# A change to a kernel

A Trainium2 kernel in raw Bass. Each change is traced through the code before it is run; then its result is given, and at the end why.

## The inputs

From the reference program:

~~~python
kernel_name = 'mk_gps_d1_gnn_r8_7035f7'
~~~

The reference program's inputs, by name, type and shape:

~~~text
x: float32 [6250, 256]
src: int32 [100000]
dst: int32 [100000]
edge_type_8: int32 [100000]
L0_gnn_bases: float32 [2, 30, 256, 256]
L0_gnn_coeffs: float32 [2, 8, 30]
L0_gnn_self_loops: float32 [2, 256, 256]
L0_mix_wq: float32 [256, 256]
L0_mix_bq: float32 [256]
L0_mix_wk: float32 [256, 256]
L0_mix_bk: float32 [256]
L0_mix_wv: float32 [256, 256]
L0_mix_bv: float32 [256]
L0_mix_wo: float32 [256, 256]
L0_mix_bo: float32 [256]
L0_ffn_router_w: float32 [32, 256]
L0_ffn_router_b: float32 [32]
L0_ffn_W1: float32 [32, 256, 64]
L0_ffn_b1: float32 [32, 64]
L0_ffn_W2: float32 [32, 64, 256]
L0_ffn_b2: float32 [32, 256]
~~~

## The kernel

This version passes the check below. Parts that the changes do not touch are left out, as marked.

~~~python
from contextlib import ExitStack
import numpy as np
import concourse.bass as bass
from concourse import mybir
F32 = mybir.dt.float32
F32R = mybir.dt.float32r
BF16 = mybir.dt.bfloat16
I32 = mybir.dt.int32
ALU = mybir.AluOpType
ACT = mybir.ActivationFunctionType
AX = mybir.AxisListType
ds = bass.ds
P = 128
N, D = 6250, 256
NB = -(-N // P)
NP = NB * P
LAST = N - (NB - 1) * P
H2 = D // P
NE = 100000
# ... lines 20 to 26 stand in the diff
RG = 16
FREE = 2
HALF = 2
ROW = D + 4
SKIP = 1 << 20
XS, XG = 16, 4
WARM = 116
HD = 32
E, HID = 32, 64
# ... lines 36 to 39 left out
def take(eng, sem, n=1):
    eng.wait_ge(sem, n)
    eng.sem_inc(sem, -n)
class Scope:
    def __init__(self, nc, ctx, tag):
        self.nc, self.ctx, self.tag = nc, ctx, tag
    def sb(self, name, shape, dt=F32):
        return self.ctx.enter_context(self.nc.sbuf_tensor(f"{self.tag}_{name}", shape, dt))
    def ps(self, name, shape, dt=F32):
        return self.ctx.enter_context(self.nc.psum_tensor(f"{self.tag}_{name}", shape, dt))
    def sem(self, name):
        return self.nc.alloc_semaphore(f"{self.tag}_{name}")
def blocks_in_twos(eng, step):
    step(0, 0, False)
    with eng.Fori(0, NB // 2) as i:
        step(i * 2 + 1, 1, True)
        step(i * 2 + 2, 0, True)
class Shared:
    def __init__(self, nc, ctx):
        s = Scope(nc, ctx, "g")
        self.xT = s.sb("xT", [P, H2, NP])
        self.dst = s.sb("dst", [P, NTP])
        self.idx = s.sb("idx", [P, NTP], I32)
# ... lines 63 to 68 left out
        self.dinv = s.sb("dinv", [P, NB])
        self.kvn = s.sb("kvn", [P, H2, P + P // HD])
        self.dve_own, self.scattered = s.sem("dve_own"), s.sem("scattered")
# ... lines 72 to 93 stand in the diff
    PIECE = 2048
# ... lines 95 to 102 stand in the diff
        s = Scope(nc, ctx, "pre")
        xs = s.sb("xs", [P, NB, D])
        st = s.sb("st", [P, G, 6])
# ... lines 106 to 115 stand in the diff
        bf = s.sb("bf", [P, 1])
        bi = s.sb("bi", [P, 1], I32)
        iti = s.sb("iti", [P, P], I32)
        bni = s.sb("bni", [P, NB + 1], I32)
        uio = s.sb("uio", [1, NG - RG], I32)
        ush = s.sb("ush", [1, NG - RG], I32)
        idi = s.sb("idi", [P, P], I32)
# ... lines 123 to 164 stand in the diff
                    eng.wait_ge(w_ps, 4 * (n - BUF + 1))
# ... lines 166 to 177 stand in the diff
        def _(eng):
            eng.memset(cf[:, :, :], 0.0).then_inc(cf_zero, 1)
            eng.memset(xs[:, NB - 1, :], 0.0).then_inc(x_pad, 1)
            eng.iota(idi[:, :], [[-1, P]], base=0, channel_multiplier=1).then_inc(io, 1)
            eng.iota(iti[:, :], [[1, P]], base=0, channel_multiplier=0).then_inc(io, 1)
# ... lines 183 to 188 stand in the diff
            eng.dma_start(dl[:, :], a["dst"][P - 1:P, :].to_broadcast([P, NTP])).then_inc(e_in, 16)
            eng.wait_ge(bi_ok, 1)
# ... lines 191 to 195 left out
        def _(eng):
            V = nc.vector
# ... lines 198 to 213 stand in the diff
                    ins = V.tensor_scalar(xs[:, c * G + j, :], xs[:, c * G + j, :], mv[:, c % 2, j, 0:1],
                                          sd[:, c % 2, 1, j:j + 1], ALU.subtract, ALU.mult)
                ins.then_inc(xn_ok, 1)
            def low_part(b):
                eng.wait_ge(high_ok, b + 1)
                if b >= 2:
                    eng.wait_ge(chunk_ok, NC * (b - 1))
                V.tensor_tensor(low[:, b % 2, :, :], g.xT[:, :, b * P:(b + 1) * P], high[:, b % 2, :, :],
                                ALU.subtract).then_inc(low_ok, 1)
# ... lines 223 to 229 stand in the diff
                seq(V.tensor_reduce(bf[:, :], before[:, :], AX.X, ALU.add))
                V.tensor_copy(bi[:, :], bf[:, :]).then_inc(bi_ok, 1)
                seq(V.tensor_scalar(ush[:, :], dl[0:1, TPG - 1:(NG - RG) * TPG:TPG], 7, None, ALU.logical_shift_right))
# ... lines 233 to 235 left out
            V.tensor_scalar(g.ident[:, :], idi[:, :], 0.0, None, ALU.is_equal).then_inc(const_ok, 1)
            V.memset(g.zero[:, :], 0.0)
# ... lines 238 to 252 stand in the diff
            def turn(b):
                if b % G == 0:
                    eng.wait_ge(xn_ok, b // G + 1)
                if b >= 4 and b % 2 == 0:
                    eng.wait_ge(xT_ok, b // 2 - 1)
                for h in range(H2):
                    mm = nc.tensor.transpose(pT[:, b % 4, h * P:(h + 1) * P], xs[:, b, h * P:(h + 1) * P],
                                             g.ident[:, :])
                if b % 2 or b == NB - 1:
                    mm.then_inc(xT_ps, 1)
            def weights(n):
                eng.wait_ge(bs_in[n % BUF], 64 * (n // BUF + 1))
                for q in range(4):
                    i = 4 * n + q
                    if i >= 2:
                        eng.wait_ge(w_sb, i - 1)
                    nc.tensor.matmul(psum[0:4 * R, 6 + i % 2, :], cf[:, n // NPC, :], bs[:, n % BUF, q * 512:(q + 1) * 512],
                                     start=True, stop=True).then_inc(w_ps, 1)
            def multiply(b):
# ... lines 272 to 278 stand in the diff
                            mm = nc.tensor.matmul(psum[:, n, 0:hi - lo], x[i][:, h, :], w[j][:, h, lo:hi],
# ... lines 280 to 296 stand in the diff
                eng.wait_ge(var_ok, c + 1)
                nc.scalar.activation(sd[:, c % 2, 0, :], mv[:, c % 2, :, 1], ACT.Sqrt, bias=eps[:, :]).then_inc(std_ok, 1)
            def turned(b):
                n = min(2, NB - b)
                eng.wait_ge(xT_ps, b // 2 + 1)
                nc.scalar.copy(g.xT[:, :, b * P:(b + n) * P].rearrange("p h (k n) -> p k h n", k=n),
                               pT[:, b % 4:b % 4 + n, :].rearrange("p k (h n) -> p k h n", h=H2)).then_inc(xT_ok, 1)
            def weights(n):
                if n >= 2:
                    eng.wait_ge(w_out[n % 2], 16 * (n // 2))
                for q in range(4):
                    i = 4 * n + q
                    eng.wait_ge(w_ps, i + 1)
                    nc.scalar.copy(wst[:, n % 2, q * 512:(q + 1) * 512], psum[0:4 * R, 6 + i % 2, :]).then_inc(w_sb, 1)
                eng.wait_ge(w_sb, 4 * n + 4)
# ... lines 312 to 317 stand in the diff
                    eng.wait_ge(stored[b % 2], 16 * (b // 2))
                for n, (lo, hi) in enumerate(CH):
                    eng.wait_ge(chunk_ok, NC * b + n + 1)
# ... lines 321 to 346 stand in the diff
class Aggregate:
    def __init__(self, nc, s, g, l):
# ... lines 349 to 353 left out
        self.pagg = s.ps("pagg", [P, 2, 512])
        sems = g.agg_sems
        self.pairs = s.sem("pairs")
        self.groups_in, self.gate, self.ring_ok = sems["groups_in"], sems["gate"], sems["ring_ok"]
        self.landed = [s.sem(f"landed{j}") for j in range(RG)]
        self.agg_ok, self.agg_free = sems["agg_ok"], sems["agg_free"]
# ... lines 360 to 364 left out
    def count(self, eng, between=None):
        for q in range(NG):
            eng.wait_ge(self.landed[q % RG], 16 * sum(min(TPG, NT - p * TPG) for p in range(q % RG, q + 1, RG)))
            eng.sem_inc(self.groups_in, 1)
            if between:
                between(q)
    def gather(self, eng):
        for q in range(NG):
            if q >= RG and q % FREE == 0:
                last = eng.value_load(self.g.reuse[0:1, q + FREE - 1 - RG:q + FREE - RG], min_val=2, max_val=NG + NB)
                eng.wait_ge(self.pairs, last)
                eng.sem_inc(self.gate, 1)
            for t in range(min(TPG, NT - q * TPG)):
                at = q * TPG + t
# ... lines 379 to 381 left out
    def begin(self, eng):
        eng.sem_inc(self.agg_free, 2)
        for h in range(HALF):
            eng.sem_inc(self.oh_free[h], 1)
# ... lines 386 to 403 left out
    def sum(self, eng, b, k):
        nc, g, pagg, n = self.nc, self.g, self.pagg, TPG // HALF
# ... lines 406 to 408 left out
        with eng.Fori(q0, q1 + 1) as q:
            eng.wait_ge(self.groups_in, q + 1)
            for h in range(HALF):
                take(eng, self.oh_ok[h])
                for i in range(n):
                    t = h * n + i
                    mm = nc.tensor.matmul(pagg[:, k, 0:self.width], self.oh[:, h, i, :],
                                          self.ring[:, ds(q & (RG - 1), 1), t, 0:self.width].rearrange("p o n -> p (o n)"),
                                          start=False, stop=False, skip_group_check=True)
                    if t == 0:
                        mm.then_inc(self.pairs, 1)
                    elif i == n - 1:
                        mm.then_inc(self.oh_free[h], 1)
# ... lines 422 to 438 stand in the diff
        bkv = s.sb("bkv", [P, 2 * D])
        cut = s.sb("cut", [P, 2, H2, P])
# ... lines 441 to 445 left out
        mask = s.sb("mask", [P, P])
# ... lines 447 to 452 stand in the diff
        wr_in, kv_in, zrow_ok, zeroed = (s.sem(n) for n in ("wr_in", "kv_in", "zrow_ok", "zeroed"))
        xn_ok, xT_ps, high_ok, low_ok, split_ok = (s.sem(n) for n in ("xn_ok", "xT_ps", "high_ok", "low_ok", "split_ok"))
# ... lines 455 to 461 stand in the diff
        mat = lambda name: a[name].rearrange("(h p) d -> p h d", p=P)
        block = ctx.enter_context(nc.Block())
        @block.sync
        def _(eng):
            ZT = MAXT // XS
            def zeros(q):
                if q % 12 == 6 and q // 12 < XS:
# ... lines 469 to 475 stand in the diff
            eng.dma_start(bkv[:, D:2 * D], row("L0_mix_bv")).then_inc(kv_in, 16)
# ... lines 477 to 483 stand in the diff
            agg.gather(eng)
        @block.vector
        def _(eng):
            V = nc.vector
            def seq(ins):
                ins.then_inc(dve_own, 1)
                take(eng, dve_own)
            def low_part():
                take(eng, high_ok)
                V.tensor_tensor(low[:, :, :], pT[:, 0:D].rearrange("p (h n) -> p h n", h=H2), high[:, :, :],
                                ALU.subtract).then_inc(low_ok, 1)
            def keys(k):
                take(eng, er_ok)
                V.scalar_tensor_tensor(out=kf[:, k, :], in0=ke[:, k, :], scalar=1.0, in1=kr[:, k, :],
                                       op0=ALU.min, op1=ALU.add).then_inc(kf_ok, 1)
            def finish(b, k):
# ... lines 500 to 508 stand in the diff
                take(eng, p_ok)
                V.tensor_tensor(kt[:, k, :], pk[:, 0:D], bkv[:, 0:D], ALU.add).then_inc(kt_ok, 1)
                V.tensor_tensor(vb[:, k, :, 0:P], pk[:, D:2 * D].rearrange("p (h n) -> p h n", h=H2),
                                bkv[:, D:2 * D].rearrange("p (h n) -> p h n", h=H2), ALU.add).then_inc(p_free, 1)
            def step(b, k, prev):
                agg.onehots(eng, b, seq)
                if prev:
                    low_part()
                    keys(1 - k)
                finish(b, k)
                front(k)
            eng.sem_inc(p_free, 1)
            agg.begin(eng)
            V.memset(zrow[:, :], 0.0).then_inc(zrow_ok, 1)
            eng.wait_ge(zrow_ok, 1)
            V.memset(zrow[:, D:D + 1].bitcast(I32), SKIP).then_inc(zrow_ok, 1)
# ... lines 525 to 529 left out
            for h in range(H2):
# ... lines 531 to 537 stand in the diff
            agg.end(eng)
            eng.wait_ge(kv_done, 1)
            for h in range(H2):
                V.tensor_tensor(g.kvn[:, h, 0:P], pkv[:, h * D:h * D + P], mask[:, :], ALU.mult)
                ins = V.tensor_copy(ksum[:, h:h + 1], pkv[:, h * D + P:h * D + P + 1])
            seq(ins)
            for h in range(H2):
                ins = V.tensor_scalar(g.kvn[:, h, P:], mask[:, 0:P:HD], ksum[:, h:h + 1], None, ALU.mult)
# ... lines 546 to 553 stand in the diff
                mm.then_inc(p_ok, 1)
            def outer(k, last=False):
                take(eng, kf_ok)
                n = LAST if last else P
                for h in range(H2):
                    mm = nc.tensor.matmul(pkv[:, h * D:h * D + P + 2], kf[0:n, k, h * P:(h + 1) * P], vb[0:n, k, h, :],
                                          start=False, stop=(last and h == H2 - 1), skip_group_check=True)
                if last:
                    mm.then_inc(kv_done, 1)
            def multiply():
                take(eng, low_ok)
                x, w = (high, low), (whigh, wlow)
                for n in range(2 * W):
                    take(eng, chunk_free)
                    for h in range(H2):
                        for i, j in ((0, 0), (0, 1), (1, 0)):
                            mm = nc.tensor.matmul(pm[:, n % W, 0:CW], x[i][:, h, :], w[j][:, h, n * CW:(n + 1) * CW],
# ... lines 571 to 576 stand in the diff
                    outer(1 - k)
                    multiply()
                take(eng, xn_ok)
                for h in range(H2):
# ... lines 581 to 587 stand in the diff
            outer((NB - 1) % 2, last=True)
            multiply()
# ... lines 590 to 598 stand in the diff
                    take(eng, chunk_ok)
                    ins = nc.scalar.copy(rows[:, k, n * CW:(n + 1) * CW], pm[:, n % W, 0:CW])
                    ins.then_inc(chunk_free if n < 2 * W - 1 else rows_ok, 1)
# ... lines 602 to 613 stand in the diff
                nc.scalar.activation(ke[:, k, :], kt[:, k, :], ACT.Exp)
                nc.scalar.activation(kr[:, k, :], kt[:, k, :], ACT.Relu).then_inc(er_ok, 1)
# ... lines 616 to 637 stand in the diff
        rw = s.sb("rw", [P, H2, E])
# ... lines 639 to 642 left out
        wo = s.sb("wo", [P, H2, D])
        bo = s.sb("bo", [P, D])
        bq = s.sb("bq", [P, H2])
        cut = s.sb("cut", [P, H2, P])
# ... lines 647 to 649 left out
        pT = s.ps("pT", [P, 2 * H2, P])
        pq = s.ps("pq", [P, 512])
        pnd = s.ps("pnd", [P, 2, 512])
# ... lines 653 to 659 stand in the diff
        mat = lambda name: a[name].rearrange("(h p) d -> p h d", p=P)
        block = ctx.enter_context(nc.Block())
        def steps(eng, step):
# ... lines 663 to 667 left out
            for n in range(4 + (NB - 10) // 2 * 2, END + 1):
                step(n, n % 2, lambda lag, n=n: 0 <= n + lag < NB)
        @block.sync
        def _(eng):
# ... lines 672 to 677 stand in the diff
        @block.gpsimd
# ... lines 679 to 682 left out
        def _(eng):
# ... lines 684 to 689 left out
            def step(n, k, there):
# ... lines 691 to 695 left out
                if feature:
                    take(eng, grown)
                    ins = V.scalar_tensor_tensor(out=qf[:, k, :, :], in0=qe[:, j, :, :], scalar=1.0, in1=qr[:, j, :, :],
                                                 op0=ALU.min, op1=ALU.add)
                if attended:
                    both = pnd[:, j, 0:H2 * (P + C)].rearrange("p (h w) -> p h w", h=H2)
# ... lines 702 to 723 stand in the diff
                                          .to_broadcast([P, H2, C, HD]), ALU.mult)
# ... lines 725 to 732 left out
            V.memset(r.x2[:, :, D + 3:ROW], 0.0)
# ... lines 734 to 740 stand in the diff
        def _(eng):
            def step(n, k, there):
                j = 1 - k
                if there(0):
                    agg.sum(eng, n, k)
                if there(3) or there(1) or there(-2):
# ... lines 747 to 754 stand in the diff
                            mm = nc.tensor.transpose(pT[:, at + h, :], src[:, j, h * P:(h + 1) * P], g.ident[:, :])
                if there(0) and not there(3):
                    mm.then_inc(projected, 1)
                if there(-3):
                    for h in range(H2):
                        mm = nc.tensor.matmul(pq[:, D:D + E], turned[:, H2 + h, :], rw[:, h, :], start=(h == 0), stop=(h == H2 - 1))
                if there(5):
                    for o in range(H2):
                        for h in range(H2):
                            mm = nc.tensor.matmul(pq[:, o * P:(o + 1) * P], wq[:, h, o * P:(o + 1) * P], cut[:, h, :],
                                                  start=(h == 0), stop=(h == H2 - 1))
                mm.then_inc(queried, 1)
                if there(3):
                    for h in range(H2):
                        mm = nc.tensor.matmul(pnd[:, k, h * (P + C):(h + 1) * (P + C)], qf[:, j, h, :], g.kvn[:, h, :],
# ... lines 770 to 776 stand in the diff
        def _(eng):
            def cut_of(n):
                return nc.scalar.copy(cut[:, :, :], g.xT[:, :, ds(n * P, P)])
            def step(n, k, there):
                take(eng, queried)
                if there(5):
                    for h in range(H2):
                        nc.scalar.activation(qe[:, k, h, :], pq[:, h * P:(h + 1) * P], ACT.Exp, bias=bq[:, h:h + 1])
                        ins = nc.scalar.activation(qr[:, k, h, :], pq[:, h * P:(h + 1) * P], ACT.Relu, bias=bq[:, h:h + 1])
                    ins.then_inc(grown, 1)
                if there(-3):
                    ins = nc.scalar.copy(r.lg[:, ds((n - 3) * E, E)], pq[:, D:D + E])
                lo, hi = (0 if there(1) else H2), (2 * H2 if there(-2) else H2)
                if lo < hi:
                    ins = nc.scalar.copy(turned[:, lo:hi, :], pT[:, lo:hi, :])
                if there(6):
                    ins = cut_of(n + 6)
                if not isinstance(n, int) or n < END:
# ... lines 795 to 803 stand in the diff
class Routed:
    def __init__(self, s):
        self.x2 = s.sb("x2", [P, NB, ROW])
        self.lg = s.sb("lg", [P, NB * E])
def experts(nc, g, a, r, out):
    with ExitStack() as ctx:
# ... lines 810 to 829 left out
        xb = flat[:, 0:XS * ROW].rearrange("p (t d) -> p t d", d=ROW)
        w1 = s.sb("w1", [P, E, H2 * HID + 1])
        w2 = s.sb("w2", [HID + 1, E, D])
        ws = s.sb("ws", [P, 4, H2 * HID + 1])
        xf = s.sb("xf", [P, 8, D])
        xT = flat[:, XS * ROW:XS * ROW + 2 * D].rearrange("p (k h n) -> p k h n", k=2, h=H2)
# ... lines 836 to 838 left out
        pT, ph, py = psum[:, 0:2, :], psum[0:HID, 2:4, :], psum[:, 4:6, :]
# ... lines 840 to 842 left out
        nearly, eps_ok, std_ok = (s.sem(n) for n in ("nearly", "eps_ok", "std_ok"))
        dve_own, scattered = g.dve_own, g.scattered
        xf_ok, xT_ps, xT_ok, h_ps, h_ok, y_ps, y_ok, bank_ok = (s.sem(n) for n in (
            "xf_ok", "xT_ps", "xT_ok", "h_ps", "h_ok", "y_ps", "y_ok", "bank_ok"))
        x_in = [s.sem(f"x_in{k}") for k in range(XS // XG)]
# ... lines 848 to 889 left out
            def turn(t):
                for h in range(H2):
                    mm = nc.tensor.transpose(pT[:, t % 2, h * P:(h + 1) * P], xf[:, t % 8, h * P:(h + 1) * P], g.ident[:, :])
                mm.then_inc(xT_ps, 1)
# ... lines 894 to 938 left out
            def norm(t):
                if t % XG == 0:
                    eng.wait_ge(x_in[t % XS // XG], 16 * (t // XS + 1))
                if t >= 8:
                    eng.wait_ge(xT_ps, t - 7)
                x = xb[:, t % XS, :]
                V.tensor_scalar(xf[:, t % 8, :], x[:, 0:D], x[:, D + 1:D + 2], x[:, D + 2:D + 3],
                                ALU.subtract, ALU.mult).then_inc(xf_ok, 1)
# ... lines 947 to 1008 left out
            def turned(t):
                if t % XG == 0:
                    of.append(experts_of(eng, t))
                if t >= 2:
                    eng.wait_ge(h_ps, t - 1)
                nc.scalar.copy(ws[:, t % 4, :].unsqueeze(1), w1[:, ds(of[-1][t % XG], 1), :])
                eng.wait_ge(xT_ps, t + 1)
                nc.scalar.copy(xT[:, t % 2, :, :], pT[:, t % 2, 0:D].rearrange("p (h n) -> p h n", h=H2)).then_inc(xT_ok, 1)
# ... lines 1017 to 1076 left out
~~~

## The check

Each version is built for the chip and then run in the instruction-level simulator with its race detector on. The run must end, and the outputs must be finite and agree with the reference within bounds. A version can fail by a data race, a semaphore race, a deadlock, NaN or inf, wrong values, a read of memory that it has not written, or a refusal by the build. The simulator fills memory that was never written with NaN and refuses most reads of bytes that still belong to an earlier tile. The race detector takes semaphore waits and drains, with what follows from them, as order. Queue order serves between TensorE's matmuls and transposes, except in the row-tile case below; on another engine it does not order a compute instruction's write after an earlier compute instruction's read, whatever the distance. It also counts as data races, when nothing orders them, two engines on one PSUM bank and 32-partition quadrant, reads included; two matmuls from different row tiles of one tiling mode into one bank and quadrant; and two Pool instructions in which different Q7 cores both read or both write the same 16 partitions, the cores being counted from each operand's start partition. A wait on an engine's compute instruction covers its earlier compute instructions. Most reads of SBUF or PSUM bytes last written under another tensor's name are refused, padding included.

## Change 1, to the kernel above

~~~diff
--- before.py
+++ after.py
@@ -20,7 +20,6 @@
 NT = -(-NE // P)
 R = 8
 NBASE = 30
-RW = R + 1
 TPG = 4
 NG = -(-NT // TPG)
 NTP = NG * TPG
@@ -72,22 +71,21 @@
         self.agg_sems = {n: s.sem(n) for n in ("groups_in", "gate", "ring_ok", "agg_ok", "agg_free",
                                                *(f"oh_ok{h}" for h in range(HALF)), *(f"oh_free{h}" for h in range(HALF)))}
         dram = lambda name, shape, dt: nc.dram_tensor(name, shape, dt).ap()
-        self.table = [dram(f"table{l}", (NP * RW, D), F32) for l in range(2)]
+        self.table = [dram(f"table{l}", (NP * R, D), F32) for l in range(2)]
+        self.x1T = dram("x1T", (NP, D), F32)
         self.wrel = dram("wrel", (2 * 4 * R, D * D // 4), F32)
         self.bounds = dram("bounds", (P,), I32)
         self.bucket = dram("bucket", (MAXT * P, ROW), F32)
 def by_input(ap):
     return ap.rearrange("r (p o) -> p r o", p=D // 4)
-def load_weights(eng, g, a, wr, l, sem):
-    for h in range(H2):
-        for j in range(2):
-            at = (l * 4 + 2 * h + j) * R
-            eng.dma_start(wr[j * (P // 2):(j + 1) * (P // 2), h, 0:R * D].rearrange("p (r o) -> p r o", r=R),
-                          by_input(g.wrel[at:at + R, :])).then_inc(sem, 16)
-    eng.dma_start(wr[:, :, R * D:], a["L0_gnn_self_loops"][l].rearrange("(h p) o -> p h o", p=P)).then_inc(sem, 16)
-WEIGHTS_IN = 16 * 5
+def load_weights(eng, g, wr, l, sem, lo=0, hi=D // 4):
+    for q in range(4):
+        at, p = (l * 4 + q) * R, q % 2 * (P // 2)
+        eng.dma_start(wr[p + lo:p + hi, q // 2, :].rearrange("p (r o) -> p r o", r=R),
+                      by_input(g.wrel[at:at + R, :])[lo:hi, :, :]).then_inc(sem, 16)
+WEIGHTS_IN = 16 * 4
 def table_rows(g, l, b):
-    return g.table[l][ds(b * (P * RW), P * RW), :].rearrange("(p r) d -> p (r d)", r=RW)
+    return g.table[l][ds(b * (P * R), P * R), :].rearrange("(p r) d -> p (r d)", r=R)
 def startup(nc, g, a):
     G = 7
     NCH = NB // G
@@ -95,8 +93,8 @@
     NPC = D * D // 4 // PIECE
     NW = 2 * NPC
     BUF = 3
-    EARLY = NPC + 3
-    CH = [(lo, min(lo + 512, RW * D)) for lo in range(0, RW * D, 512)]
+    AHEAD = 6
+    CH = [(lo, lo + 512) for lo in range(0, R * D, 512)]
     NC = len(CH)
     NPAIR = (NB + 1) // 2
     with ExitStack() as ctx:
@@ -106,10 +104,8 @@
         mv = s.sb("mv", [P, 2, G, 2])
         sd = s.sb("sd", [P, 2, 2, G])
         eps = s.sb("eps", [P, 1])
-        dsti = s.sb("dsti", [P, NTP], I32)
-        eti = s.sb("eti", [P, NTP], I32)
-        srci = s.sb("srci", [P, NTP], I32)
-        dl = s.sb("dl", [P, NTP], I32)
+        edge = xs[:, 0:2 * G, :].rearrange("p b d -> p (b d)").bitcast(I32)
+        dsti, eti, srci, dl = (edge[:, k * NTP:(k + 1) * NTP] for k in range(4))
         before = s.sb("before", [P, NG - 1])
         b128i = s.sb("b128i", [P, 1], I32)
         b128 = s.sb("b128", [P, 1])
@@ -123,42 +119,35 @@
         cf = s.sb("cf", [4 * NBASE, 2, 4 * R])
         bs = s.sb("bs", [4 * NBASE, BUF, PIECE])
         wst = s.sb("wst", [4 * R, 2, PIECE])
-        rows = xs[:, :, :].rearrange("p b d -> p (b d)")[:, 0:2 * RW * D].rearrange("p (k n) -> p k n", k=2)
+        rows = s.sb("rows", [P, 2, R * D])
         high = s.sb("high", [P, 2, H2, P], F32R)
         low = s.sb("low", [P, 2, H2, P], F32R)
-        whigh = s.sb("whigh", [P, H2, RW * D], F32R)
-        wlow = s.sb("wlow", [P, H2, RW * D], F32R)
+        whigh = s.sb("whigh", [P, H2, R * D], F32R)
+        wlow = s.sb("wlow", [P, H2, R * D], F32R)
         psum = s.ps("psum", [P, 8, 512])
         pT = psum[:, 4:6, :].rearrange("p k (j n) -> p (k j) n", j=2)
         x_in = [s.sem(f"x_in{c}") for c in range(NCH)]
         x_pad, io, const_ok, e_in = (s.sem(n) for n in ("x_pad", "io", "const_ok", "e_in"))
         var_ok, std_ok, xn_ok, xT_ps, xT_ok = (s.sem(n) for n in ("var_ok", "std_ok", "xn_ok", "xT_ps", "xT_ok"))
         bi_ok, bi_out, bound_in = (s.sem(n) for n in ("bi_ok", "bi_out", "bound_in"))
-        cf_zero, cf_in, w_ps, w_sb, wr_in = (s.sem(n) for n in ("cf_zero", "cf_in", "w_ps", "w_sb", "wr_in"))
+        cf_zero, cf_in, w_ps, w_sb = (s.sem(n) for n in ("cf_zero", "cf_in", "w_ps", "w_sb"))
+        wr_in = [s.sem(f"wr_in{k}") for k in range(2)]
         bs_in = [s.sem(f"bs_in{k}") for k in range(BUF)]
         w_out = [s.sem(f"w_out{k}") for k in range(2)]
-        split_ok, high_ok, low_ok, chunk_ok, chunk_free = (s.sem(n) for n in (
-            "split_ok", "high_ok", "low_ok", "chunk_ok", "chunk_free"))
+        whigh_ok, wlow_ok, high_ok, low_ok, chunk_ok, chunk_free = (s.sem(n) for n in (
+            "whigh_ok", "wlow_ok", "high_ok", "low_ok", "chunk_ok", "chunk_free"))
         stored = [s.sem(f"stored{k}") for k in range(2)]
         dve_own = g.dve_own
         bases = [a["L0_gnn_bases"][l].rearrange("b (q i) o -> q b (i o)", q=4) for l in range(2)]
         block = ctx.enter_context(nc.Block())
         def piece_after(b):
-            return EARLY + b if EARLY + b < NW else None
+            return NPC + b if NPC + b < NW else None
         @block.sync
         def _(eng):
-            for c in range(NCH):
+            def rows_in(c):
                 full = G if c < NCH - 1 else G - 1
                 eng.dma_start(xs[:, c * G:c * G + full, :],
                               a["x"][c * G * P:(c * G + full) * P, :].rearrange("(b p) d -> p b d", p=P)).then_inc(x_in[c], 16)
-                if c == 0:
-                    eng.wait_ge(cf_zero, 1)
-                    for l in range(2):
-                        for q in range(4):
-                            eng.dma_start(cf[q * NBASE:(q + 1) * NBASE, l, q * R:(q + 1) * R],
-                                          a["L0_gnn_coeffs"][l]).then_inc(cf_in, 16)
-            eng.wait_ge(x_pad, 1)
-            eng.dma_start(xs[0:LAST, NB - 1, :], a["x"][(NB - 1) * P:N, :]).then_inc(x_in[NCH - 1], 16)
             def load(n):
                 l, c = divmod(n, NPC)
                 if n >= BUF:
@@ -166,12 +155,23 @@
                 for q in range(4):
                     eng.dma_start(bs[q * NBASE:(q + 1) * NBASE, n % BUF, :],
                                   bases[l][q, :, c * PIECE:(c + 1) * PIECE]).then_inc(bs_in[n % BUF], 16)
-            for n in range(NPC + BUF):
+            for n in range(NPC):
                 load(n)
-            for k in range(2):
-                eng.wait_ge(w_out[k], 16 * NPC // 2)
-            eng.wait_ge(xT_ps, NPAIR)
-            load_weights(eng, g, a, rows, 0, wr_in)
+                if n == BUF - 1:
+                    rows_in(0)
+                if n == BUF + 1:
+                    rows_in(1)
+            for j in range(2):
+                for k in range(2):
+                    eng.wait_ge(w_out[k], 16 * (j + 1) * NPC // 4)
+                load_weights(eng, g, rows, 0, wr_in[j], j * D // 8, (j + 1) * D // 8)
+            for n in range(NPC, NPC + BUF):
+                rows_in(n - NPC + 2)
+                load(n)
+            for c in range(2 + BUF, NCH):
+                rows_in(c)
+            eng.wait_ge(x_pad, 1)
+            eng.dma_start(xs[0:LAST, NB - 1, :], a["x"][(NB - 1) * P:N, :]).then_inc(x_in[NCH - 1], 16)
             for n in range(NPC + BUF, NW):
                 load(n)
         @block.gpsimd
@@ -183,6 +183,7 @@
             eng.iota(bni[:, :], [[P, NB + 1]], base=0, channel_multiplier=0).then_inc(io, 1)
             eng.iota(b128i[:, :], [[1, 1]], base=0, channel_multiplier=P).then_inc(io, 1)
             eng.iota(uio[:, :], [[1, NG - RG]], base=2, channel_multiplier=0).then_inc(io, 1)
+            eng.wait_ge(xT_ps, G)
             eng.dma_start(dsti[:, :], a["dst"]).then_inc(e_in, 16)
             eng.dma_start(eti[:, :], a["edge_type_8"]).then_inc(e_in, 16)
             eng.dma_start(srci[:, :], a["src"]).then_inc(e_in, 16)
@@ -198,16 +199,15 @@
             def seq(ins):
                 ins.then_inc(dve_own, 1)
                 take(eng, dve_own)
-            def norm(c):
+            def stats(c):
                 eng.wait_ge(x_in[c], 16 if c < NCH - 1 else 32)
                 for j in range(G):
                     ins = V.bn_stats(st[:, j, :], xs[:, c * G + j, :])
                 seq(ins)
-                if c >= 2:
-                    eng.wait_ge(std_ok, c - 1)
                 for j in range(G):
                     ins = V.bn_aggr(mv[:, c % 2, j, :], st[:, j, :])
                 ins.then_inc(var_ok, 1)
+            def norm(c):
                 eng.wait_ge(std_ok, c + 1)
                 seq(V.reciprocal(sd[:, c % 2, 1, :], sd[:, c % 2, 0, :]))
                 for j in range(G):
@@ -223,7 +223,7 @@
             def edges():
                 eng.wait_ge(e_in, 64)
                 V.tensor_copy(g.dst[:, :], dsti[:, :])
-                V.scalar_tensor_tensor(out=g.idx[:, :], in0=srci[:, :], scalar=float(RW), in1=eti[:, :],
+                V.scalar_tensor_tensor(out=g.idx[:, :], in0=srci[:, :], scalar=float(R), in1=eti[:, :],
                                        op0=ALU.mult, op1=ALU.add)
                 last = dl[:, TPG - 1:(NG - 1) * TPG:TPG]
                 seq(V.tensor_scalar(before[:, :], last, b128[:, 0:1], None, ALU.is_lt))
@@ -238,15 +238,20 @@
             V.tensor_copy(g.iota[:, :], iti[:, :])
             V.tensor_copy(g.blockno[:, :], bni[:, :])
             seq(V.tensor_copy(b128[:, :], b128i[:, :]))
-            for c in range(NCH):
+            for c in range(2):
+                stats(c)
                 norm(c)
-            for h in range(H2):
-                eng.wait_ge(split_ok, h + 1)
-                ins = V.tensor_tensor(wlow[:, h, :], rows[:, h, :], whigh[:, h, :], ALU.subtract)
-            ins.then_inc(split_ok, 1)
-            for b in range(NB):
+            for n, (lo, hi) in enumerate(CH):
+                eng.wait_ge(whigh_ok, n + 1)
+                V.tensor_tensor(wlow[:, :, lo:hi], rows[:, :, lo:hi], whigh[:, :, lo:hi], ALU.subtract).then_inc(wlow_ok, 1)
+                if n == 0:
+                    low_part(0)
+            for b in range(1, NB):
                 low_part(b)
-                if b == 2:
+                c, late = divmod(b - 1, 2)
+                if c + 2 < NCH:
+                    norm(c + 2) if late else stats(c + 2)
+                elif c + 2 == NCH and not late:
                     edges()
         @block.tensor
         def _(eng):
@@ -272,7 +277,9 @@
                 eng.wait_ge(low_ok, b + 1)
                 x, w = (high[:, b % 2, :, :], low[:, b % 2, :, :]), (whigh, wlow)
                 for n, (lo, hi) in enumerate(CH):
-                    if b >= 1:
+                    if b == 0:
+                        eng.wait_ge(wlow_ok, n + 1)
+                    else:
                         eng.wait_ge(chunk_free, NC * (b - 1) + n + 1)
                     for h in range(H2):
                         for i, j in ((0, 0), (0, 1), (1, 0)):
@@ -280,17 +287,17 @@
                                                   start=(h == i + j == 0), stop=(h == H2 - 1 and i == 1))
                     mm.then_inc(chunk_ok, 1)
             eng.wait_ge(const_ok, 1)
-            for b in range(NB):
+            eng.wait_ge(cf_in, 128)
+            for n in range(NPC):
+                weights(n)
+            for b in range(AHEAD):
                 turn(b)
-            eng.wait_ge(cf_in, 128)
-            for n in range(EARLY):
-                weights(n)
-            eng.wait_ge(xT_ok, NPAIR)
-            eng.wait_ge(split_ok, H2 + 1)
             for b in range(NB):
                 multiply(b)
                 if piece_after(b) is not None:
                     weights(piece_after(b))
+                if b + AHEAD < NB:
+                    turn(b + AHEAD)
         @block.scalar
         def _(eng):
             def root(c):
@@ -312,6 +319,7 @@
                 l, c = divmod(n, NPC)
                 eng.dma_start(g.wrel[l * 4 * R:(l + 1) * 4 * R, c * PIECE:(c + 1) * PIECE], wst[:, n % 2, :]).then_inc(w_out[n % 2], 16)
             def high_part(b):
+                eng.wait_ge(xT_ok, b // 2 + 1)
                 nc.scalar.copy(high[:, b % 2, :, :], g.xT[:, :, b * P:(b + 1) * P]).then_inc(high_ok, 1)
             def store(b):
                 if b >= 2:
@@ -321,26 +329,33 @@
                     nc.scalar.copy(rows[:, b % 2, lo:hi], psum[:, n, 0:hi - lo]).then_inc(chunk_free, 1)
                 eng.wait_ge(chunk_free, NC * (b + 1))
                 eng.dma_start(table_rows(g, 0, b), rows[:, b % 2, :]).then_inc(stored[b % 2], 16)
-            root(0)
-            for b in range(0, NB, 2):
-                if b // G + 1 < NCH and (b + 2) // G > b // G:
-                    root(b // G + 1)
-                turned(b)
+            eng.wait_ge(cf_zero, 1)
+            for l in range(2):
+                for q in range(4):
+                    eng.dma_start(cf[q * NBASE:(q + 1) * NBASE, l, q * R:(q + 1) * R], a["L0_gnn_coeffs"][l]).then_inc(cf_in, 16)
             for n in range(NPC):
                 weights(n)
-            eng.wait_ge(xT_ok, NPAIR)
+                if n == NPC // 2:
+                    root(0)
+            root(1)
+            for b in range(0, AHEAD, 2):
+                turned(b)
             high_part(0)
-            eng.wait_ge(wr_in, WEIGHTS_IN)
-            for h in range(H2):
-                nc.scalar.copy(whigh[:, h, :], rows[:, h, :]).then_inc(split_ok, 1)
-            for n in range(NPC, EARLY):
-                weights(n)
+            for j in range(2):
+                eng.wait_ge(wr_in[j], WEIGHTS_IN)
+            for lo, hi in CH:
+                nc.scalar.copy(whigh[:, :, lo:hi], rows[:, :, lo:hi]).then_inc(whigh_ok, 1)
+            eng.wait_ge(wlow_ok, NC)
             for b in range(NB):
                 if b + 1 < NB:
                     high_part(b + 1)
                 store(b)
                 if piece_after(b) is not None:
                     weights(piece_after(b))
+                if b % 2 == 0 and b // 2 + 2 < NCH:
+                    root(b // 2 + 2)
+                if b + AHEAD < NB and ((b + AHEAD) % 2 or b + AHEAD == NB - 1):
+                    turned((b + AHEAD) // 2 * 2)
             for k in range(2):
                 eng.wait_ge(stored[k], 16 * ((NB + 1 - k) // 2))
                 eng.wait_ge(w_out[k], 16 * NW // 2)
@@ -422,17 +437,19 @@
         nc.tensor.matmul(pagg[:, k, 0:2], g.zero[:, :], g.zero[:, 0:2], start=False, stop=True,
                          skip_group_check=True).then_inc(self.agg_ok, 1)
 def gnn_first(nc, g, a):
-    W = 3
-    CW = RW * D // (2 * W)
+    W = 2
+    CW = R * D // (2 * W)
     with ExitStack() as ctx:
         s = Scope(nc, ctx, "gnn0")
         agg = Aggregate(nc, s, g, 0)
-        rows = s.sb("rows", [P, 2, RW * D])
-        whigh = s.sb("whigh", [P, H2, RW * D], F32R)
-        wlow = s.sb("wlow", [P, H2, RW * D], F32R)
+        rows = s.sb("rows", [P, 2, R * D])
+        whigh = s.sb("whigh", [P, H2, R * D], F32R)
+        wlow = s.sb("wlow", [P, H2, R * D], F32R)
         high = s.sb("high", [P, H2, P], F32R)
         low = s.sb("low", [P, H2, P], F32R)
-        own = s.sb("own", [P, 2, D])
+        ws = s.sb("ws", [P, H2, D])
+        own = s.sb("own", [P, D])
+        x1T = s.sb("x1T", [P, 2, H2, P])
         xn = s.sb("xn", [P, D])
         dm = s.sb("dm", [P, 1])
         wkv = s.sb("wkv", [P, H2, 2 * D])
@@ -447,6 +464,7 @@
         ksum = s.sb("ksum", [P, H2])
         zrow = s.sb("zrow", [P, ROW])
         pm = s.ps("pm", [P, W, 512])
+        po = s.ps("po", [P, 512])
         pT = s.ps("pT", [P, 512])
         pk = s.ps("pk", [P, 512])
         pkv = s.ps("pkv", [P, 512])
@@ -455,7 +473,8 @@
         chunk_ok, chunk_free, rows_ok = (s.sem(n) for n in ("chunk_ok", "chunk_free", "rows_ok"))
         cut_ok, p_ok, p_free, kt_ok, er_ok, kf_ok, kv_done = (s.sem(n) for n in (
             "cut_ok", "p_ok", "p_free", "kt_ok", "er_ok", "kf_ok", "kv_done"))
-        own_in = [s.sem(f"own_in{k}") for k in range(2)]
+        own_ps, own_ok, x1T_ok = (s.sem(n) for n in ("own_ps", "own_ok", "x1T_ok"))
+        kept = [s.sem(f"kept{k}") for k in range(2)]
         stored = [s.sem(f"stored{k}") for k in range(2)]
         dve_own = g.dve_own
         row = lambda name: a[name].rearrange("(o d) -> o d", o=1).to_broadcast([P, D])
@@ -469,7 +488,8 @@
                     c = q // 12
                     eng.dma_start(g.bucket[c * ZT * P:(c + 1) * ZT * P, :].rearrange("(t p) d -> p t d", p=P),
                                   zrow[:, :].unsqueeze(1).to_broadcast([P, ZT, ROW])).then_inc(zeroed, 16)
-            load_weights(eng, g, a, rows, 1, wr_in)
+            load_weights(eng, g, rows, 1, wr_in)
+            eng.dma_start(ws[:, :, :], a["L0_gnn_self_loops"][0].rearrange("(h p) o -> p h o", p=P)).then_inc(kv_in, 16)
             eng.dma_start(wkv[:, :, 0:D], mat("L0_mix_wk")).then_inc(kv_in, 16)
             eng.dma_start(wkv[:, :, D:2 * D], mat("L0_mix_wv")).then_inc(kv_in, 16)
             eng.dma_start(bkv[:, 0:D], row("L0_mix_bk")).then_inc(kv_in, 16)
@@ -477,7 +497,7 @@
             eng.wait_ge(zrow_ok, 2)
             agg.count(eng, zeros)
             eng.wait_ge(zeroed, 16 * XS)
-            eng.wait_ge(kv_in, 64)
+            eng.wait_ge(kv_in, 80)
             eng.wait_ge(wr_in, WEIGHTS_IN)
         @block.gpsimd
         def _(eng):
@@ -500,9 +520,9 @@
                 take(eng, agg.agg_ok)
                 seq(V.tensor_scalar(dm[:, :], agg.pagg[:, k, D:D + 1], 1.0, None, ALU.max))
                 seq(V.reciprocal(g.dinv[:, ds(b, 1)], dm[:, :]))
-                take(eng, own_in[k], 16)
+                take(eng, own_ok)
                 seq(V.scalar_tensor_tensor(out=xn[:, :], in0=agg.pagg[:, k, 0:D], scalar=g.dinv[:, ds(b, 1)],
-                                           in1=own[:, k, :], op0=ALU.mult, op1=ALU.add))
+                                           in1=own[:, :], op0=ALU.mult, op1=ALU.add))
                 eng.sem_inc(agg.agg_free, 1)
                 V.tensor_scalar(xn[:, :], xn[:, :], 0.0, None, ALU.max).then_inc(xn_ok, 1)
             def front(k):
@@ -531,7 +551,7 @@
                 eng.wait_ge(split_ok, h + 1)
                 ins = V.tensor_tensor(wlow[:, h, :], rows[:, h, :], whigh[:, h, :], ALU.subtract)
             ins.then_inc(split_ok, 1)
-            eng.wait_ge(kv_in, 64)
+            eng.wait_ge(kv_in, 80)
             blocks_in_twos(eng, step)
             low_part()
             keys((NB - 1) % 2)
@@ -546,8 +566,12 @@
             seq(ins)
         @block.tensor
         def _(eng):
+            def own(k):
+                take(eng, cut_ok)
+                for h in range(H2):
+                    mm = nc.tensor.matmul(po[:, 0:D], cut[:, k, h, :], ws[:, h, :], start=(h == 0), stop=(h == H2 - 1))
+                mm.then_inc(own_ps, 1)
             def project(k):
-                take(eng, cut_ok)
                 take(eng, p_free)
                 for h in range(H2):
                     mm = nc.tensor.matmul(pk[:, :], cut[:, k, h, :], wkv[:, h, :], start=(h == 0), stop=(h == H2 - 1))
@@ -571,6 +595,7 @@
                                                   start=(h == i + j == 0), stop=(h == H2 - 1 and i == 1))
                     mm.then_inc(chunk_ok, 1)
             def step(b, k, prev):
+                own(k)
                 agg.sum(eng, b, k)
                 project(k)
                 if prev:
@@ -581,7 +606,7 @@
                     mm = nc.tensor.transpose(pT[:, h * P:(h + 1) * P], xn[:, h * P:(h + 1) * P], g.ident[:, :])
                 mm.then_inc(xT_ps, 1)
             take(eng, agg.ring_ok)
-            eng.wait_ge(kv_in, 64)
+            eng.wait_ge(kv_in, 80)
             eng.wait_ge(split_ok, H2 + 1)
             nc.tensor.matmul(pkv[:, 0:2], g.zero[:, :], g.zero[:, 0:2], start=True, stop=False, skip_group_check=True)
             blocks_in_twos(eng, step)
@@ -590,9 +615,19 @@
             eng.sem_inc(agg.groups_in, -NG)
         @block.scalar
         def _(eng):
-            def high_part():
+            def high_part(k):
                 take(eng, xT_ps)
                 nc.scalar.copy(high[:, :, :], pT[:, 0:D].rearrange("p (h n) -> p h n", h=H2)).then_inc(high_ok, 1)
+                take(eng, kept[k], 16)
+                nc.scalar.copy(x1T[:, k, :, :], pT[:, 0:D].rearrange("p (h n) -> p h n", h=H2)).then_inc(x1T_ok, 1)
+            def keep(b, k):
+                take(eng, x1T_ok)
+                eng.dma_start(g.x1T[ds(b * P, P), :], x1T[:, k, :, :].rearrange("p h n -> p (h n)")).then_inc(kept[k], 16)
+            def own_part():
+                take(eng, own_ps)
+                nc.scalar.copy(own[:, :], po[:, 0:D]).then_inc(own_ok, 1)
+            def cut_part(b, k):
+                nc.scalar.copy(cut[:, k, :, :], g.xT[:, :, ds(b * P, P)]).then_inc(cut_ok, 1)
             def store(b, k):
                 take(eng, stored[k], 16)
                 for n in range(2 * W):
@@ -602,12 +637,14 @@
                 take(eng, rows_ok)
                 eng.sem_inc(chunk_free, 1)
                 eng.dma_start(table_rows(g, 1, b), rows[:, k, :]).then_inc(stored[k], 16)
-            def step(b, k, prev):
+            def step(b, k, prev, more=True):
                 if prev:
-                    high_part()
-                nc.scalar.copy(cut[:, k, :, :], g.xT[:, :, ds(b * P, P)]).then_inc(cut_ok, 1)
-                mine = g.table[0][ds(b * (P * RW), P * RW), :].rearrange("(p r) d -> p r d", r=RW)
-                eng.dma_start(own[:, k, :], mine[:, R, :]).then_inc(own_in[k], 16)
+                    high_part(1 - k)
+                own_part()
+                if more:
+                    cut_part(b + 1, 1 - k)
+                if prev:
+                    keep(b - 1, 1 - k)
                 if prev:
                     store(b - 1, 1 - k)
                 take(eng, kt_ok)
@@ -616,22 +653,30 @@
             eng.sem_inc(chunk_free, W)
             for k in range(2):
                 eng.sem_inc(stored[k], 16)
+                eng.sem_inc(kept[k], 16)
             eng.wait_ge(wr_in, WEIGHTS_IN)
             for h in range(H2):
                 nc.scalar.copy(whigh[:, h, :], rows[:, h, :]).then_inc(split_ok, 1)
-            blocks_in_twos(eng, step)
-            high_part()
+            cut_part(0, 0)
+            step(0, 0, False)
+            with eng.Fori(0, NB // 2 - 1) as i:
+                step(i * 2 + 1, 1, True)
+                step(i * 2 + 2, 0, True)
+            step(NB - 2, 1, True)
+            step(NB - 1, 0, True, more=False)
+            high_part((NB - 1) % 2)
             store(NB - 1, (NB - 1) % 2)
+            keep(NB - 1, (NB - 1) % 2)
             for k in range(2):
                 eng.wait_ge(stored[k], 16)
+                eng.wait_ge(kept[k], 16)
 def gnn_second(nc, g, a, r):
     with ExitStack() as ctx:
         s = Scope(nc, ctx, "gnn1")
         agg = Aggregate(nc, s, g, 1)
-        own = s.sb("own", [P, 2, D])
+        x1T = s.sb("x1T", [P, 2, H2, P])
+        ws = s.sb("ws", [P, H2, D])
         xb = s.sb("xb", [P, 2, D])
-        sm = s.sb("sm", [P, D])
-        xbo = s.sb("xbo", [P, D])
         xf = s.sb("xf", [P, 2, D])
         on = s.sb("on", [P, 2, D])
         turned = s.sb("turned", [P, 2 * H2, P])
@@ -653,7 +698,7 @@
         po = s.ps("po", [P, 2, 512])
         q_in, load, node_ok = (s.sem(n) for n in ("q_in", "load", "node_ok"))
         projected, queried, grown, copied, normed = (s.sem(n) for n in ("projected", "queried", "grown", "copied", "normed"))
-        own_in = [s.sem(f"own_in{k}") for k in range(2)]
+        xb_in, x1T_in = ([s.sem(f"{n}{k}") for k in range(2)] for n in ("xb_in", "x1T_in"))
         dve_own = g.dve_own
         FIRST, END = -5, NB + 2
         C = P // HD
@@ -672,6 +717,7 @@
             eng.dma_start(wq[:, :, :], mat("L0_mix_wq")).then_inc(q_in, 16)
             eng.dma_start(bq[:, :], a["L0_mix_bq"]).then_inc(q_in, 16)
             eng.dma_start(wo[:, :, :], mat("L0_mix_wo")).then_inc(load, 16)
+            eng.dma_start(ws[:, :, :], a["L0_gnn_self_loops"][1].rearrange("(h p) o -> p h o", p=P)).then_inc(load, 16)
             eng.dma_start(bo[:, :], a["L0_mix_bo"].rearrange("(o d) -> o d", o=1).to_broadcast([P, D])).then_inc(load, 16)
             eng.dma_start(rw[:, :, :], a["L0_ffn_router_w"].rearrange("(h p) e -> p h e", p=P)).then_inc(load, 16)
             agg.count(eng)
@@ -702,22 +748,21 @@
                     ins = V.tensor_scalar(rden[:, 0, :].rearrange("p (h c) -> p h c", h=H2), both[:, :, P:P + C], 1e-6, None, ALU.add)
                 if total:
                     take(eng, agg.agg_ok)
-                    take(eng, own_in[j], 32)
-                    V.scalar_tensor_tensor(out=sm[:, :], in0=agg.pagg[:, j, 0:D], scalar=g.dinv[:, ds(n - 1, 1)],
-                                           in1=own[:, j, :], op0=ALU.mult, op1=ALU.add)
-                    ins = V.tensor_tensor(xbo[:, :], xb[:, j, :], bo[:, :], ALU.add)
+                    take(eng, xb_in[j], 16)
+                    ins = V.tensor_tensor(xb[:, j, :], xb[:, j, :], bo[:, :], ALU.add)
                 if attended or total:
                     seq(ins)
                 if attended:
                     ins = V.reciprocal(rden[:, 1, :], rden[:, 0, :])
                 if total:
-                    eng.sem_inc(agg.agg_free, 1)
-                    ins = V.tensor_tensor(sm[:, :], sm[:, :], xbo[:, :], ALU.add)
+                    ins = V.scalar_tensor_tensor(out=xb[:, j, :], in0=agg.pagg[:, j, 0:D], scalar=g.dinv[:, ds(n - 1, 1)],
+                                                 in1=xb[:, j, :], op0=ALU.mult, op1=ALU.add)
                 if attended or total:
                     seq(ins)
                 if total:
+                    eng.sem_inc(agg.agg_free, 1)
                     x2 = r.x2[:, ds(n - 1, 1), 0:D].rearrange("p o d -> p (o d)")
-                    ins = V.tensor_tensor(x2, sm[:, :], po[:, j, 0:D], ALU.add)
+                    ins = V.tensor_tensor(x2, xb[:, j, :], po[:, j, 0:D], ALU.add)
                 if attended:
                     ins = V.tensor_tensor(heads(on[:, k, :].rearrange("p (h w) -> p h w", h=H2)), heads(both[:, :, 0:P]),
                                           rden[:, 1, :].rearrange("p (h c) -> p h c", h=H2).unsqueeze(3)
@@ -734,7 +779,7 @@
             eng.wait_ge(node_ok, 1)
             V.tensor_copy(r.x2[:, :, D:D + 1].bitcast(I32), nodei[:, :].unsqueeze(2))
             agg.begin(eng)
-            eng.wait_ge(load, 48)
+            eng.wait_ge(load, 64)
             steps(eng, step)
             agg.end(eng)
         @block.tensor
@@ -747,8 +792,11 @@
                     take(eng, normed)
                 take(eng, copied)
                 if there(0):
+                    take(eng, x1T_in[k], 16)
                     for h in range(H2):
-                        mm = nc.tensor.matmul(po[:, k, 0:D], turned[:, h, :], wo[:, h, :], start=(h == 0), stop=(h == H2 - 1))
+                        nc.tensor.matmul(po[:, k, 0:D], turned[:, h, :], wo[:, h, :], start=(h == 0), stop=False)
+                    for h in range(H2):
+                        mm = nc.tensor.matmul(po[:, k, 0:D], x1T[:, k, h, :], ws[:, h, :], start=False, stop=(h == H2 - 1))
                 for lag, src, at in ((1, on, 0), (-2, xf, H2)):
                     if there(lag):
                         for h in range(H2):
@@ -770,7 +818,7 @@
                                               start=True, stop=True)
                     mm.then_inc(projected, 1)
             eng.wait_ge(q_in, 32)
-            eng.wait_ge(load, 48)
+            eng.wait_ge(load, 64)
             steps(eng, step)
             eng.sem_inc(agg.groups_in, -NG)
         @block.scalar
@@ -795,9 +843,9 @@
                     ins.then_inc(copied, 1)
                 if there(0):
                     rows = LAST if isinstance(n, int) and n == NB - 1 else P
-                    mine = g.table[1][ds(n * (P * RW), P * RW), :].rearrange("(p r) d -> p r d", r=RW)
-                    eng.dma_start(own[:, k, :], mine[:, R, :]).then_inc(own_in[k], 16)
-                    eng.dma_start(xb[0:rows, k, :], a["x"][ds(n * P, rows), :]).then_inc(own_in[k], 16)
+                    eng.dma_start(xb[0:rows, k, :], a["x"][ds(n * P, rows), :]).then_inc(xb_in[k], 16)
+                if there(1):
+                    eng.dma_start(x1T[:, 1 - k, :, :].rearrange("p h n -> p (h n)"), g.x1T[ds((n + 1) * P, P), :]).then_inc(x1T_in[1 - k], 16)
             cut_of(0).then_inc(copied, 1)
             eng.wait_ge(q_in, 32)
             steps(eng, step)
~~~

### Trace

Step 1. Hunks in order.
- Constants: RW goes. Tables become (NP*R, D), and a DRAM `x1T` (NP, D) is added. `load_weights` now covers a partition range; WEIGHTS_IN is 64.
- startup: `dsti, eti, srci, dl` become views of `xs[:, 0:14, :]`. `rows` gets its own tensor. Adds `wr_in[2]`, `whigh_ok`, `wlow_ok`; CH has 4 chunks in banks 0-3; AHEAD = 6.
- startup queues: sync interleaves loads, gpsimd waits `xT_ps` >= G, vector splits stats from norm, and tensor and scalar run turn/turned alongside multiply/store.
- gnn_first: W = 2, new PSUM `po`, and `ws`, `own`, `x1T`. Semaphores `own_ps`, `own_ok`, `x1T_ok`, `kept[2]`. `high_part` gains a second copy, and `keep`, `own_part`, `cut_part` are new. `kv_in` is 80.
- gnn_second: `x1T`, `ws`, `xb_in`, `x1T_in`; the self loop accumulates into `po`; `sm` and `xbo` go; `load` is 64.

Step 2. Space. In startup `rows` adds 16384 bytes, the four edge tensors free 4*3136 = 12544, and whigh/wlow free 4096: net -256. gnn_first: -2048 -4096 -1024 +2048 +2048 = -3072. gnn_second: -4096 +4096 = 0. PSUM in gnn_first is pagg 2, pm 2, po, pT, pk, pkv = 8 banks. All fits.

Step 3. Weight halves. NPC = 8, and each piece holds 8 input rows. For j = 0 sync waits for 32 on each `w_out[k]`, which is pieces 0-3, rows 0-31, exactly `lo:hi` = 0:32. `weights(n)` waits for 16*(n//2) before the next use of a slot, so the counts cannot be mixed. j = 1 waits for 64. `wr_in[j]` gets 4*16 = 64, as waited for.

Step 4. Edge views. 4*784 = 3136 elements fit in 3584. Could the DMA land before blocks 0-13 are turned? `xT_ps` rises on odd blocks, so 7 means block 13 is transposed, and that follows norm(1). `eng.wait_ge(xT_ps, G)` closes it. turn(13) runs in PE loop 7, while `edges()` runs at vector b = 11 (c = 5), so no cycle forms.

Step 5. Startup queue progress. ACT loop 0: high_part(1), store(0), weights(8), root(2). root(2) needs stats(2), which vector issues at b = 1 after low_part(1), which needs only high_part(1). norm(2) at b = 2 then needs root(2). turn(7) in PE loop 1 needs norm(1), already done, and ACT loop 1 issues turned(6) after it. turn(14) in PE loop 8 has norm(2). At the end, b = 42 issues turn(48) and turned(48); `xT_ps` reaches 25, as waited for. The loads wait on `w_ps` counts already due: load(8) waits for 24, load(11) for 36. No cycle.

Step 6. Startup reuse. The removed `std_ok` wait in stats: stats(2) follows norm(1), which waited for `std_ok` 2, so root(0) has read `mv[0]`. `rows` is overwritten by store(0) only after `eng.wait_ge(wlow_ok, NC)`. pT banks 4 and 5: turn(4) waits for `xT_ok` 1, so turned(0) has left bank 4, and each pair owns a bank. high[0] for block 2 is written after store(0) saw all four chunks of multiply(0).

Step 7. gnn_first, `po`, `own`, `cut`. PE own(b+1) takes `cut_ok`, which ACT raises after the own_part(b) copy, so `po` is free again. `own` is rewritten after high_part took `xT_ps`, which follows finish(b) through `xn_ok`. cut[1-k] is rewritten after the same `xT_ps`, which follows project(b-1). These three are ordered.

Step 8. gnn_first, the second read of `pT`. ACT now runs:
`nc.scalar.copy(high..., pT[:, 0:D]...).then_inc(high_ok, 1)`
`take(eng, kept[k], 16)`
`nc.scalar.copy(x1T[:, k, :, :], pT[:, 0:D]...).then_inc(x1T_ok, 1)`.
The vector engine does `take(eng, high_ok)` and then `V.tensor_tensor(low, pT[:, 0:D]..., high, ALU.subtract)`. Is there an order between the x1T copy and that subtract? Both are released once the first copy is complete or issued. `pT` is [P, 512] fp32, one 2 KiB bank, and both read columns 0-255 on all four quadrants.

Step 9. Following the first trip: ACT step 1 calls high_part(0). `kept[0]` was preloaded with 16, so the take passes at once and the second copy starts right behind the first. Vector step 1 runs onehots, then low_part, which waits only on `high_ok`. The vector engine waits on neither `x1T_ok` (only ACT's `keep` takes it) nor any other later ACT increment before the subtract. In the other direction, `kept` is raised by ACT's own DMA, never after `low_ok`. So neither read precedes the other. A middle trip (b = 3) is the same with `kept` refilled by the DMA of two blocks earlier, and the final high_part((NB-1)%2) against the last low_part() likewise. The Trainium skill's PSUM page says ScalarE and VectorE on one bank and quadrant collide even when both only read, and the check counts that as a race.

Step 10. The other neighbour of that copy: PE transposes of block b into pT. multiply() takes `chunk_free` four times with two preloaded, so two come from store(b-1), after the x1T copy. That side is ordered, so only the ACT/vector pair is open.

Step 11. gnn_second, briefly. x1T[1-k] is loaded for block n+1 after ACT takes `queried` of step n, which follows PE's use in step n-1. `po` opens with start on h = 0 and closes on the ws matmul, one group of fp32 operands. `load` gets four DMAs, 64. Some of the DVE lines there are left out; nothing shown fails earlier than step 9.

Step 12. Weighing. Startup appears ordered, and space and counts agree. The one fault found is the unordered pair of reads of the `pT` bank by ScalarE and VectorE in gnn_first, present in every block and on every schedule from the first trip. The forecast is a data race through a PSUM bank conflict.

Verdict before the run: it fails with a data race (chance of passing: 5 in 100).

### Result

The version failed with a data race.

~~~text
PsumBankConflict: PSUM bank conflict (core 0): DVE READ(gnn0_pT) and the earlier Activation READ(gnn0_pT) both use PSUM bank 5, partitions 0-31, and nothing orders them: the earlier instruction is Activation instruction #427 and engine DVE is only synchronized with Activation instructions through #426.
Prior Instruction I-7657 : ACT TensorCopy out=[dt.float32@gnn0_x1T_set:[[512, 128], [1, 256]]] in=[dt.float32@gnn0_pT_set:[[512, 128], [1, 256]]]  update:S[gnn0_x1T_ok]++1
Current Instruction I-7106 : DVE TensorTensor out=[dt.float32r@gnn0_low_set:[[256, 128], [1, 256]]] in=[dt.float32@gnn0_pT_set:[[512, 128], [1, 256]], dt.float32r@gnn0_high_set:[[256, 128], [1, 256]]] op=AluOpType.subtract  update:S[gnn0_low_ok]++1
~~~

## Trying a fix

Step 9 found it. Activation #427 is the `x1T` copy and #426 the `high` copy whose `high_ok` releases the DVE subtract. Both reads use `gnn0_pT`, bank 5. Copying `x1T` first puts both ScalarE reads behind `high_ok`, with no new semaphore.

~~~diff
--- before.py
+++ after.py
@@ -618,7 +618,7 @@
             def high_part(k):
                 take(eng, xT_ps)
-                nc.scalar.copy(high[:, :, :], pT[:, 0:D].rearrange("p (h n) -> p h n", h=H2)).then_inc(high_ok, 1)
                 take(eng, kept[k], 16)
                 nc.scalar.copy(x1T[:, k, :, :], pT[:, 0:D].rearrange("p (h n) -> p h n", h=H2)).then_inc(x1T_ok, 1)
+                nc.scalar.copy(high[:, :, :], pT[:, 0:D].rearrange("p (h n) -> p h n", h=H2)).then_inc(high_ok, 1)
             def keep(b, k):
                 take(eng, x1T_ok)
~~~

The DVE wait on `high_ok` now covers both ScalarE reads, and PE reaches the next transposes through `low_ok`. The new wait before `high` is for `kept[k]`, preloaded or raised by the DMA of two blocks earlier, so no cycle forms. Counts and space stay the same. The remaining risk is a second fault in `gnn_second`, whose vector lines are partly left out, or in the table values; neither shows in the printed lines. Chance of passing: 84 in 100.

The patched version passed the check.

The run confirms that with both ScalarE reads ahead of `high_ok` the check passes; the patched version was not run on a chip. The patch cures the fault and leaves the rest of the change standing. It gives up an overlap: `high`, and with it the subtract in `low_part`, now also waits for `kept[k]` and for the `x1T` copy. The printed lines show no other place with the same slip.

## Why change 1 failed

The deciding rule is in the check's text and in the Trainium skill's PSUM page: accesses by two engines to one bank and quadrant conflict when nothing orders them, reads included. In the passing kernel `high_part` read `pT` once, before `high_ok`, so the wait in `low_part` covered it.

A chip would be harmed whenever the reads overlap: the page measured ScalarE-read with VectorE-read raising `PSUM_COLLISION` on 20/20 executes, with mostly wrong data. This kernel on a chip: not run.

The trace in hindsight. Steps 8 and 9 decided it, and they hold. The bank in the message agrees with step 2's list: pagg 0-1, pm 2-3, po 4, pT 5. The recount agrees: -256, -3072 and 0 bytes; eight PSUM banks; 25 pairs; `load` 64. Step 11 rested partly on left-out vector lines. The patched version keeps the startup and gnn_second changes and the `po`, `own` and `cut` lines of gnn_first, so for the simulator its pass settles the doubts of steps 3 to 7 and 11. Step 10 rests on its own argument, because the patch moves that read of `pT` ahead of `high_ok`, where `low_ok` orders it too.

To carry over. When a change adds a second read of a PSUM bank after the increment that releases another engine onto that bank, check that some wait orders the two reads; two reads from different engines on one bank and quadrant already conflict when nothing orders them.
